# A change to a kernel

A Trainium2 kernel in raw Bass. Each change is traced through the code before it is run; then its result is given, and at the end why.

## The inputs

From the reference program:

~~~python
kernel_name = 'mk_seq_preln_d1_jaxref_r8_da3bb0'
~~~

The reference program's inputs, by name, type and shape:

~~~text
L0_attn_x: float32 [8, 512, 128]
L0_attn_Wq: float32 [128, 128]
L0_attn_bq: float32 [128]
L0_attn_Wk: float32 [128, 128]
L0_attn_bk: float32 [128]
L0_attn_Wv: float32 [128, 128]
L0_attn_bv: float32 [128]
L0_attn_Wo: float32 [128, 128]
L0_attn_bo: float32 [128]
L0_ffn_Wg_s: float32 [256, 128]
L0_ffn_Wu_s: float32 [256, 128]
L0_ffn_Wd_s: float32 [128, 256]
L0_ffn_Wg: float32 [8, 256, 128]
L0_ffn_Wu: float32 [8, 256, 128]
L0_ffn_Wd: float32 [8, 128, 256]
L0_ffn_Wr: float32 [8, 128]
L0_ffn_rb: float32 [8]
~~~

## The kernel

This version passes the check below.

~~~python
from contextlib import ExitStack
import numpy as np
import concourse.bass as bass
from concourse import mybir
ALU = mybir.AluOpType
ACT = mybir.ActivationFunctionType
F32 = mybir.dt.float32
F16 = mybir.dt.float16
U32 = mybir.dt.uint32
P = 128
ROWS, SEQ, DM = 8, 512, 128
HEADS, DK = 16, 8
GROUPS, PER = 4, 4
TT = SEQ // P
EXP, HID, CH = 9, 256, 2
ROUTED = EXP - 1
PAD = ROUTED + 6
EPS = 1e-5
GRID = 128.0
MAGIC_K, MAGIC_Q = 1.5 * 2.0 ** 15, 2.0 ** 15
KSCALE = 8.0
QSCALE = (GRID / KSCALE) * 30.0 / (np.sqrt(DK) * 2.0 * np.pi)
SIN_SCALE = -float(np.nextafter(np.float32(2.0 * np.pi / GRID), np.float32(0.0)))
XSCALE, WSCALE = 256.0, 64.0
HSCALE = 16.0
UNSCALE = 1.0 / (XSCALE * WSCALE)
DOWN_UNSCALE = 1.0 / (HSCALE * WSCALE)
HALVES = 2 * GROUPS * TT
UNITS = HALVES // 2
EARLY = 2
PIECES = EXP * CH
RING = 4
LAG = 4
LAST_SUMS = {0: 14, 2: 15}
PAIRS = HEADS // 2
SUM_ROW, BACK_ROW = 24, 25
S_COPYO, S_OUT, S_RES = 4, 4, 5
S_APPLY2, S_XT2, S_COPYX2 = 7, 8, 9
S_ROUTE, S_LOGIT, S_TANH, S_TOP = 10, 11, 12, 15
S_LN1, S_APPLY1 = 0, 2
S_NEGK = 12
S_XT1, S_COPYX1, S_Q, S_COPYQ, S_K, S_COPYK, S_V, S_COPYV = 3, 4, 7, 8, 9, 10, 11, 12
S_FFN, EVEN = 14, 13
GATE_SLOT = {13: 0, 14: 1, 15: 3, 16: 6, 17: 13}
UP_SLOT = {13: 0, 14: 2, 15: 5, 16: 6, 17: 13}
DOWN_SLOT = {12: 2, 13: 3, 14: 4, 15: 8, 16: 9, 17: 15}
G15, G16, G17 = 15, 16, 17
def part_slot(late, p, part):
    if p in late:
        return HALVES + late[p]
    return S_FFN + (3 * p + part) * (HALVES - S_FFN) // (3 * EVEN)
def parts_at(late, part):
    return [[(back, p) for back in (2, 1) for p in range(PIECES)
             if part_slot(late, p, part) == s + HALVES * (back - 1)] for s in range(HALVES)]
GATES_AT, UPS_AT, DOWNS_AT = parts_at(GATE_SLOT, 0), parts_at(UP_SLOT, 1), parts_at(DOWN_SLOT, 7)
def sine_attention_moe_kernel(nc, x, wq, bq, wk, bk, wv, bv, wo, bo, wgu, wd, wr, rb, ident, out):
    with ExitStack() as ctx:
        def sb(name, shape, dt=F32):
            return ctx.enter_context(nc.sbuf_tensor(name, shape, dt))
        def ps(name, shape):
            return ctx.enter_context(nc.psum_tensor(name, shape, F32))
        def sem(name):
            return ctx.enter_context(nc.semaphore(name))
        score = [ps(f"score{i}", [P, 2, SEQ]) for i in range(2)]
        o_ps = ps("o_ps", [P, SEQ])
        g_ps = ps("g_ps", [P, SEQ])
        u_ps = ps("u_ps", [P, SEQ])
        d_ps = ps("d_ps", [P, SEQ])
        x_all = sb("x_all", [P, ROWS * TT * DM])
        keys = [sb(f"keys{i}", [P, PAIRS, SEQ], F16) for i in range(2)]
        queries = [sb(f"queries{i}", [P, PAIRS, SEQ], F16) for i in range(2)]
        magic = sb("magic", [P, 1])
        vals = [sb(f"vals{i}", [P, TT, HEADS * 32]) for i in range(2)]
        attn = [sb(f"attn{i}", [P, PER, SEQ]) for i in range(RING)]
        wgu_f = sb("wgu_f", [P, EXP * 2 * HID])
        wgu_hi = sb("wgu_hi", [P, EXP * 2 * HID], F16)
        wgu_lo = sb("wgu_lo", [P, EXP * 2 * HID], F16)
        wd_f = sb("wd_f", [P, EXP * CH * DM])
        wd_hi = sb("wd_hi", [P, EXP * CH * DM], F16)
        wd_lo = sb("wd_lo", [P, EXP * CH * DM], F16)
        wq_s, wk_s, wv_s, wo_s, id_s = (sb(n, [P, DM]) for n in ("wq_s", "wk_s", "wv_s", "wo_s", "id_s"))
        bv_s, bo_s = sb("bv_s", [P, DM]), sb("bo_s", [P, DM])
        bq_s, bk_s, bqs, bks = (sb(n, [P, 1]) for n in ("bq_s", "bk_s", "bqs", "bks"))
        wr_s, rb_s = sb("wr_s", [P, ROUTED]), sb("rb_s", [P, ROUTED])
        stats = [sb(f"stats{i}", [P, TT, 6]) for i in range(2)]
        mv = [sb(f"mv{i}", [P, TT, 2]) for i in range(2)]
        var_eps = [sb(f"var_eps{i}", [P, TT]) for i in range(2)]
        rstd = [sb(f"rstd{i}", [P, TT]) for i in range(2)]
        xn = [sb(f"xn{i}", [P, TT, DM]) for i in range(2)]
        turn_v, turn_p = sb("turn_v", [P, 1]), sb("turn_p", [P, 1])
        minus_half = sb("minus_half", [P, TT])
        xn_t = sb("xn_t", [P, SEQ])
        qf, kf = sb("qf", [P, SEQ]), sb("kf", [P, SEQ])
        q_parts, k_parts, k_minus = (sb(n, [P, 2, SEQ], F16) for n in ("q_parts", "k_parts", "k_minus"))
        o_t = sb("o_t", [P, SEQ])
        x2_t = sb("x2_t", [P, SEQ])
        x2_hi = [sb(f"x2_hi{i}", [P, SEQ], F16) for i in range(2)]
        x2_lo = [sb(f"x2_lo{i}", [P, SEQ], F16) for i in range(2)]
        gate = [wgu_f[:, i * SEQ:(i + 1) * SEQ] for i in (0, 1)]
        hid = [wgu_f[:, i * SEQ:(i + 1) * SEQ] for i in (2, 3)]
        scaled = [wgu_f[:, i * SEQ:(i + 1) * SEQ].rearrange("p (t n) -> p t n", t=TT) for i in (4, 5)]
        acc = wgu_f[:, 6 * SEQ:7 * SEQ].rearrange("p (t n) -> p t n", t=TT)
        halves = wgu_f[:, 7 * SEQ:9 * SEQ].bitcast(F16)
        hid_hi = [halves[:, i * SEQ:(i + 1) * SEQ] for i in (0, 1)]
        hid_lo = [halves[:, i * SEQ:(i + 1) * SEQ] for i in (2, 3)]
        logit, tanh_z = sb("logit", [P, TT, ROUTED]), sb("tanh_z", [P, TT, ROUTED])
        prob, rest = sb("prob", [P, TT, PAD]), sb("rest", [P, TT, PAD])
        top8, wanted = sb("top8", [P, TT, 8]), sb("wanted", [P, TT, 8])
        weight = sb("weight", [P, TT, ROUTED])
        q_three, k_three = (nc.dram_tensor(n, (P, 3, SEQ), F16, kind="Internal").ap() for n in ("q_three", "k_three"))
        q_four, k_four = (nc.dram_tensor(n, (P, 4, SEQ), F16, kind="Internal").ap() for n in ("q_four", "k_four"))
        ld_x0, ld_x, ld_id, ld_qk, ld_wv, ld_small, ld_wo, ld_gu, ld_r = (
            sem(n) for n in ("ld_x0", "ld_x", "ld_id", "ld_qk", "ld_wv", "ld_small", "ld_wo", "ld_gu", "ld_r"))
        consts = sem("consts")
        magic_step, magic_rows = sem("magic_step"), sem("magic_rows")
        bias_ready = sem("bias_ready")
        weights_split = sem("weights_split")
        split_step = sem("split_step")
        stats_done = [sem(f"stats_done{i}") for i in range(2)]
        mv_done = [sem(f"mv_done{i}") for i in range(2)]
        var_ready = [sem(f"var_ready{i}") for i in range(2)]
        rstd_ready = [sem(f"rstd_ready{i}") for i in range(2)]
        xn_ready = [sem(f"xn_ready{i}") for i in range(2)]
        res_ready = sem("res_ready")
        xt1_done, xt_ready = sem("xt1_done"), sem("xt_ready")
        q_done, k_done, v_done = sem("q_done"), sem("k_done"), sem("v_done")
        qf_ready, kf_ready, v_ready = sem("qf_ready"), sem("kf_ready"), sem("v_ready")
        q_hi_ready, k_hi_ready = sem("q_hi_ready"), sem("k_hi_ready")
        q_split, k_split, k_negated = sem("q_split"), sem("k_split"), sem("k_negated")
        q_stored, k_stored = sem("q_stored"), sem("k_stored")
        q_loaded, k_loaded = sem("q_loaded"), sem("k_loaded")
        scored = sem("scored")
        sined = sem("sined")
        summed = sem("summed")
        o_ready, y_done, x1_done = sem("o_ready"), sem("y_done"), sem("x1_done")
        xt2_done, x2_ready, x2_hi_ready, x2_lo_ready = (sem(n) for n in ("xt2_done", "x2_ready", "x2_hi_ready", "x2_lo_ready"))
        r_done, logit_ready, tanh_ready = sem("r_done"), sem("logit_ready"), sem("tanh_ready")
        prob_ready, top_ready, wanted_ready, rest_ready, weight_ready = (
            sem(n) for n in ("prob_ready", "top_ready", "wanted_ready", "rest_ready", "weight_ready"))
        gate_done, up_done, gate_ready, hid_ready, down_done = (
            sem(n) for n in ("gate_done", "up_done", "gate_ready", "hid_ready", "down_done"))
        hid_hi_ready, hid_split = sem("hid_hi_ready"), sem("hid_split")
        scaled_ready = sem("scaled_ready")
        acc_added = sem("acc_added")
        acc_free = sem("acc_free")
        def x_row(b):
            return x_all[:, bass.ds(b * (TT * DM), TT * DM)]
        def x_tile(b, t):
            return x_all[:, bass.ds(b * (TT * DM) + t * DM, DM)]
        block = ctx.enter_context(nc.Block())
        def held(eng, value):
            return value if isinstance(value, int) else eng.snap(value)
        class Has:
            def __init__(self, b):
                loop = not isinstance(b, int)
                self.first = not loop and b == 0
                self.attend = loop or b < ROWS
                self.next = loop or b + 1 < ROWS
                self.prev = loop or 1 <= b
                self.prev2 = loop or 2 <= b
            def back(self, n):
                return self.prev if n == 1 else self.prev2
        def first_pieces(j, p):
            return p < 2 and isinstance(j, int) and j == 0
        def steps(eng, prologue, step, epilogue):
            prologue()
            step(0, 0, Has(0))
            step(1, 1, Has(1))
            with eng.Fori(0, (ROWS - 4) // 2) as i:
                step(i * 2 + 2, 0, Has(i))
                step(i * 2 + 3, 1, Has(i))
            for b in range(ROWS - 2, ROWS + 1):
                step(b, b % 2, Has(b))
            epilogue()
        @block.sync
        def _(sync):
            x_tiles = x.rearrange("b (t p) d -> p b t d", p=P)
            out_rows = out.rearrange("b (t p) d -> b p t d", p=P)
            def load_x(b):
                sync.dma_start(x_row(b).rearrange("p (t d) -> p t d", t=TT), x_tiles[:, b]).then_inc(ld_x if b else ld_x0, 16)
            load_x(0)
            sync.dma_start(id_s[:, :], ident).then_inc(ld_id, 16)
            sync.dma_start(wk_s[:, :], wk).then_inc(ld_qk, 16)
            sync.dma_start(bk_s[:, :], bk).then_inc(ld_qk, 16)
            sync.dma_start(wq_s[:, :], wq).then_inc(ld_qk, 16)
            sync.dma_start(bq_s[:, :], bq).then_inc(ld_qk, 16)
            sync.dma_start(wv_s[:, :], wv).then_inc(ld_wv, 16)
            sync.dma_start(bv_s[:, :], bv.partition_broadcast(P)).then_inc(ld_small, 16)
            sync.dma_start(bo_s[:, :], bo.partition_broadcast(P)).then_inc(ld_small, 16)
            sync.dma_start(rb_s[:, :], rb.partition_broadcast(P)).then_inc(ld_small, 16)
            sync.dma_start(wr_s[:, :], wr).then_inc(ld_r, 16)
            load_x(1)
            def store_q(split_count):
                sync.wait_ge(q_split, split_count)
                hi, lo = (q_parts[:, i:i + 1, :] for i in range(2))
                twice = lambda part: part.broadcast_to([P, 2, SEQ])
                sync.dma_start(q_four[:, 0:2], twice(hi)).then_inc(q_stored, 16)
                sync.dma_start(q_four[:, 2:4], twice(lo)).then_inc(q_stored, 16)
                sync.dma_start(q_three[:, 0:2], twice(hi)).then_inc(q_stored, 16)
                sync.dma_start(q_three[:, 2:3], lo).then_inc(q_stored, 16)
            def store_k(split_count):
                sync.wait_ge(k_split, split_count)
                sync.dma_start(k_three[:, 0:2], k_parts[:, :, :]).then_inc(k_stored, 16)
                sync.dma_start(k_three[:, 2:3], k_parts[:, 0:1, :]).then_inc(k_stored, 16)
                sync.wait_ge(k_negated, split_count)
                sync.dma_start(k_four[:, 0:2], k_minus[:, :, :]).then_inc(k_stored, 16)
                sync.dma_start(k_four[:, 2:4], k_minus[:, :, :]).then_inc(k_stored, 16)
            def load_heads(tile, three, four, loaded):
                for i in range(2):
                    for row, n, dram in ((0, 3, three), (32, 4, four)):
                        heads = dram.rearrange("(j i d) g t -> i (d g) j t", j=PAIRS, i=2)
                        row += 64 * i
                        sync.dma_start(tile[row:row + DK * n, :, :], heads[i]).then_inc(loaded, 16)
            def load_queries(par, stored_count):
                sync.wait_ge(q_stored, stored_count)
                load_heads(queries[par], q_three, q_four, q_loaded)
            def load_keys(par, stored_count):
                sync.wait_ge(k_stored, stored_count)
                load_heads(keys[par], k_three, k_four, k_loaded)
            def prepare(n, par):
                split_count, stored_count = held(sync, n + 1), held(sync, n * 64 + 64)
                store_q(split_count)
                load_queries(par, stored_count)
                store_k(split_count)
                load_keys(par, stored_count)
            def store(j):
                row, count = held(sync, j), held(sync, j * ROUTED + ROUTED)
                sync.wait_ge(acc_added, count)
                sync.dma_start(out_rows[bass.ds(row, 1)].rearrange("a p t d -> p (a t) d"), acc[:, :, :]).then_inc(acc_free, 16)
            def prologue():
                store_k(1)
                store_q(1)
                sync.wait_ge(magic_rows, 2)
                load_keys(0, 64)
                load_queries(0, 64)
                sync.dma_start(wgu_f[:, :].rearrange("p (e c) -> p e c", e=EXP),
                               wgu.rearrange("e p c -> p e c")).then_inc(ld_gu, 16)
                for b in range(2, ROWS):
                    load_x(b)
                sync.dma_start(wo_s[:, :], wo).then_inc(ld_wo, 16)
                sync.dma_start(wd_f[:, :].rearrange("p (e c n) -> p e c n", e=EXP, c=CH),
                               wd.rearrange("e (c p) n -> p e c n", p=P)).then_inc(acc_free, 16)
            def step(b, par, has):
                if has.next:
                    if has.first:
                        sync.wait_ge(magic_rows, 4)
                    prepare(b + 1, 1 - par)
                if has.prev2:
                    store(b - 2)
            def epilogue():
                store(ROWS - 1)
                sync.wait_ge(acc_free, 16 * ROWS + 16)
                sync.wait_ge(q_stored, 64 * ROWS)
                sync.wait_ge(k_stored, 64 * ROWS)
            steps(sync, prologue, step, epilogue)
        @block.tensor
        def _(pe):
            def transposes(n, which, bank):
                pe.wait_ge(xn_ready[which], n + 1)
                for t in range(TT):
                    mm = pe.transpose(bank[:, t * P:(t + 1) * P], xn[which][:, t, :], id_s[:, :])
                return mm
            def xt1(n, prev2):
                if prev2:
                    pe.wait_ge(hid_ready, (n - 3) * PIECES + G15)
                transposes(n, 0, u_ps).then_inc(xt1_done, 1)
            def project_q(n, has):
                pe.wait_ge(xt_ready, n + 1)
                if has and has.prev2:
                    pe.wait_ge(gate_ready, (n - 3) * PIECES + G16 + 1)
                elif has and has.prev:
                    pe.wait_ge(x1_done, n - 1)
                elif has:
                    pe.wait_ge(v_ready, n)
                pe.matmul(g_ps[:, :], wq_s[:, :], xn_t[:, :], start=True, stop=True).then_inc(q_done, 1)
            def project_k(n):
                pe.wait_ge(qf_ready, n + 1)
                pe.matmul(g_ps[:, :], wk_s[:, :], xn_t[:, :], start=True, stop=True).then_inc(k_done, 1)
            def project_v(n, read):
                pe.wait_ge(read, n + 1)
                for t in range(TT):
                    mm = pe.matmul(g_ps[:, t * P:(t + 1) * P], xn_t[:, t * P:(t + 1) * P], wv_s[:, :],
                                   start=True, stop=True)
                mm.then_inc(v_done, 1)
            def scores(b, par, u, first):
                j, kt, h = u // 2 // TT, u // 2 % TT, u % 2
                if u == 0:
                    pe.wait_ge(q_loaded, b * 64 + 64)
                    pe.wait_ge(k_loaded, b * 64 + 64)
                if not (first and u < 2):
                    pe.wait_ge(sined, b * HALVES + u - 1)
                for i in range(2):
                    rows = slice(64 * i, 64 * i + 64)
                    mm = pe.matmul(score[h][:, i, :], keys[par][rows, 2 * j + h, kt * P:(kt + 1) * P],
                                   queries[par][rows, 2 * j + h, :], start=True, stop=True)
                mm.then_inc(scored, 1)
            def sum_values(b, par, k, first):
                j, kt = k // TT, k % TT
                pe.wait_ge(sined, b * HALVES + 2 * k + 2)
                if k == 0:
                    pe.wait_ge(v_ready, b + 1)
                    if not first:
                        pe.wait_ge(o_ready, b)
                for a in range(PER):
                    h = (j * PER + a) * 32
                    mm = pe.matmul(o_ps[32 * a:32 * a + 32, :], vals[par][:, kt, h:h + 32], attn[k % RING][:, a, :],
                                   start=(k == 0), stop=(k == UNITS - 1))
                mm.then_inc(summed, 1)
            def project_out(j, prev2):
                pe.wait_ge(o_ready, j + 1)
                if prev2:
                    pe.wait_ge(gate_ready, (j - 1) * PIECES + G15 + 1)
                else:
                    pe.wait_ge(v_ready, j + 2)
                for t in range(TT):
                    mm = pe.matmul(g_ps[:, t * P:(t + 1) * P], o_t[:, t * P:(t + 1) * P], wo_s[:, :],
                                   start=True, stop=True)
                mm.then_inc(y_done, 1)
            def xt2(j, prev2):
                if prev2:
                    pe.wait_ge(hid_ready, (j - 1) * PIECES + G16 + 1)
                transposes(j, 1, u_ps).then_inc(xt2_done, 1)
            def route(j):
                pe.wait_ge(x2_ready, j + 1)
                pe.wait_ge(x2_hi_ready, j + 1)
                for t in range(TT):
                    mm = pe.matmul(u_ps[:, t * ROUTED:(t + 1) * ROUTED], x2_t[:, t * P:(t + 1) * P], wr_s[:, :],
                                   start=True, stop=True)
                mm.then_inc(r_done, 1)
            def times_x2(bank, w, x):
                pe.matmul(bank[:, :], wgu_hi[:, w:w + P], x2_hi[x][:, :], start=True, stop=False)
                pe.matmul(bank[:, :], wgu_hi[:, w:w + P], x2_lo[x][:, :], start=False, stop=False)
                return pe.matmul(bank[:, :], wgu_lo[:, w:w + P], x2_hi[x][:, :], start=False, stop=True)
            def gate_product(b, par, back, p, has):
                j = b - back
                if p == 0:
                    pe.wait_ge(x2_lo_ready, j + 1)
                if p == G16 and has.prev:
                    pe.wait_ge(x1_done, b)
                if has.next and (p == G17 or (p == 0 and not has.prev2)):
                    pe.wait_ge(v_ready, b + 2)
                if p or has.prev2:
                    pe.wait_ge(gate_ready, j * PIECES + p)
                w = (p // CH) * 2 * HID + p % CH * P
                times_x2(g_ps, w, (par + back) % 2).then_inc(gate_done, 1)
            def up_product(b, par, back, p, has):
                j = b - back
                if p == G15 and has.next:
                    pe.wait_ge(xt_ready, b + 2)
                if has.prev and (p == G17 or (p == 0 and not has.prev2)):
                    pe.wait_ge(logit_ready, b)
                if p or has.prev2:
                    pe.wait_ge(hid_ready, j * PIECES + p)
                w = (p // CH) * 2 * HID + HID + p % CH * P
                times_x2(u_ps, w, (par + back) % 2).then_inc(up_done, 1)
            def down(j, p, has):
                e, c = p // CH, p % CH
                pe.wait_ge(hid_split, j * PIECES + p + 1)
                if c == 0 and (e or has.prev2):
                    pe.wait_ge(scaled_ready, j * EXP + e)
                w = slice(p * DM, p * DM + DM)
                for t in range(TT):
                    o, h = slice(t * P, t * P + P), slice(t * P, t * P + P)
                    pe.matmul(d_ps[:, o], hid_hi[p % 2][:, h], wd_hi[:, w],
                              start=(c == 0 and t == 0), stop=False, skip_group_check=True)
                    pe.matmul(d_ps[:, o], hid_hi[p % 2][:, h], wd_lo[:, w], start=False, stop=False, skip_group_check=True)
                    mm = pe.matmul(d_ps[:, o], hid_lo[p % 2][:, h], wd_hi[:, w], start=False,
                                   stop=(c == CH - 1 and t == TT - 1), skip_group_check=True)
                mm.then_inc(down_done, 1)
            def prologue():
                pe.wait_ge(ld_id, 16)
                xt1(0, False)
                pe.wait_ge(ld_qk, 64)
                pe.wait_ge(xt_ready, 1)
                pe.matmul(d_ps[:, :], wk_s[:, :], xn_t[:, :], start=True, stop=True).then_inc(k_done, 1)
                project_q(0, None)
                pe.wait_ge(ld_wv, 16)
                project_v(0, qf_ready)
            def gates(b, par, s, has):
                for back, p in GATES_AT[s]:
                    if has.back(back):
                        gate_product(b, par, back, p, has)
            def ups(b, par, s, has):
                for back, p in UPS_AT[s]:
                    if has.back(back):
                        up_product(b, par, back, p, has)
            def downs(b, s, has):
                for back, p in DOWNS_AT[s]:
                    if has.back(back):
                        down(b - back, p, has)
            def step(b, par, has):
                if isinstance(b, int) and b == 1:
                    for q in (ld_wo, acc_free, ld_r):
                        pe.wait_ge(q, 16)
                    pe.wait_ge(weights_split, 2 * EXP)
                for s in range(HALVES):
                    if has.attend:
                        scores(b, par, s, has.first)
                    if s % 2 == 0 and s >= LAG and has.attend:
                        sum_values(b, par, (s - LAG) // 2, has.first)
                    if s in LAST_SUMS and has.prev:
                        sum_values(b - 1, 1 - par, LAST_SUMS[s], False)
                    gates(b, par, s, has)
                    ups(b, par, s, has)
                    downs(b, s, has)
                    if has.prev:
                        if s == S_OUT:
                            project_out(b - 1, has.prev2)
                        if s == S_XT2:
                            xt2(b - 1, has.prev2)
                        if s == S_ROUTE:
                            route(b - 1)
                    if has.next:
                        if s == S_XT1:
                            xt1(b + 1, has.prev2)
                        if s == S_Q:
                            project_q(b + 1, has)
                        if s == S_K:
                            project_k(b + 1)
                        if s == S_V:
                            project_v(b + 1, kf_ready)
            def epilogue():
                b, has = ROWS + 1, Has(ROWS + 1)
                has.prev = False
                for s in range(S_FFN + 2):
                    gates(b, b % 2, s, has)
                    ups(b, b % 2, s, has)
                    downs(b, s, has)
            steps(pe, prologue, step, epilogue)
        @block.scalar
        def _(act):
            def copy_xt(n, first):
                act.wait_ge(xt1_done, n + 1)
                if not first:
                    act.wait_ge(v_done, n)
                act.activation(xn_t[:, :], u_ps[:, :], ACT.Copy).then_inc(xt_ready, 1)
            def scale_q(n, first):
                act.wait_ge(q_done, n + 1)
                if not first:
                    act.wait_ge(q_split, n)
                act.activation(qf[:, :], g_ps[:, :], ACT.Identity, bias=bqs[:, 0:1], scale=float(QSCALE)).then_inc(qf_ready, 1)
            def scale_k(n, first, bank):
                act.wait_ge(k_done, n + 1)
                if not first:
                    act.wait_ge(k_split, n)
                act.activation(kf[:, :], bank[:, :], ACT.Identity, bias=bks[:, 0:1], scale=KSCALE).then_inc(kf_ready, 1)
            def sine(b, u, first):
                k = u // 2
                act.wait_ge(scored, b * HALVES + u + 1)
                if not (first and k < RING):
                    act.wait_ge(summed, b * UNITS + k - RING + 1)
                act.activation(attn[k % RING][:, 2 * (u % 2):2 * (u % 2) + 2, :], score[u % 2][:, :, :], ACT.Sin,
                               scale=SIN_SCALE).then_inc(sined, 1)
            def copy_o(j):
                act.wait_ge(summed, j * UNITS + UNITS)
                act.activation(o_t[:, :], o_ps[:, :], ACT.Copy).then_inc(o_ready, 1)
            def copy_x2(j, x):
                act.wait_ge(xt2_done, j + 1)
                act.activation(x2_t[:, :], u_ps[:, :], ACT.Copy, scale=XSCALE).then_inc(x2_ready, 1)
                act.activation(x2_hi[x][:, :], u_ps[:, :], ACT.Copy, scale=XSCALE).then_inc(x2_hi_ready, 1)
            def tanh_half(j):
                act.wait_ge(logit_ready, j + 1)
                act.activation(tanh_z[:, :, :], logit[:, :, :], ACT.Tanh, scale=0.5).then_inc(tanh_ready, 1)
            def silu(j, p):
                act.wait_ge(gate_done, j * PIECES + p + 1)
                if p >= 2:
                    act.wait_ge(hid_ready, j * PIECES + p - 1)
                act.activation(gate[p % 2][:, :], g_ps[:, :], ACT.Silu, scale=UNSCALE).then_inc(gate_ready, 1)
            def prologue():
                act.preload_act_table(ACT.Silu)
                act.wait_ge(ld_qk, 64)
                act.activation(bqs[:, :], bq_s[:, :], ACT.Copy, scale=float(QSCALE)).then_inc(bias_ready, 1)
                act.activation(bks[:, :], bk_s[:, :], ACT.Copy, scale=KSCALE).then_inc(bias_ready, 1)
                act.wait_ge(bias_ready, 2)
                copy_xt(0, True)
                scale_k(0, True, d_ps)
                act.wait_ge(kf_ready, 1)
                act.activation(k_parts[:, 0, :], kf[:, :], ACT.Copy).then_inc(k_hi_ready, 1)
                scale_q(0, True)
                act.wait_ge(qf_ready, 1)
                act.activation(q_parts[:, 0, :], qf[:, :], ACT.Copy).then_inc(q_hi_ready, 1)
            def silus(b, s, has):
                for back, p in GATES_AT[s]:
                    if has.back(back):
                        silu(b - back, p)
            def step(b, par, has):
                for s in range(HALVES):
                    if has.attend:
                        sine(b, s, has.first)
                    silus(b, s, has)
                    if has.prev:
                        if s == S_COPYO:
                            copy_o(b - 1)
                        if s == S_COPYX2:
                            copy_x2(b - 1, 1 - par)
                        if s == S_TANH:
                            tanh_half(b - 1)
                    if has.next:
                        if s == S_COPYX1:
                            copy_xt(b + 1, False)
                        if s == S_COPYQ:
                            scale_q(b + 1, False)
                        if s == S_COPYK:
                            scale_k(b + 1, False, g_ps)
            def epilogue():
                b, has = ROWS + 1, Has(ROWS + 1)
                has.prev = False
                for s in range(S_FFN + 2):
                    silus(b, s, has)
            steps(act, prologue, step, epilogue)
        @block.vector
        def _(dve):
            def turn_after(signal, count):
                dve.wait_ge(signal, count)
                dve.memset(turn_v[:, :], 0.0)
            def norm_stats(n, which):
                for t in range(TT):
                    ins = dve.bn_stats(stats[which][:, t, :], x_tile(n, t))
                ins.then_inc(stats_done[which], 1)
                turn_after(stats_done[which], n + 1)
                for t in range(TT):
                    ins = dve.bn_aggr(mv[which][:, t, :], stats[which][:, t, :])
                ins.then_inc(mv_done[which], 1)
                dve.wait_ge(mv_done[which], n + 1)
                dve.tensor_scalar(var_eps[which][:, :], mv[which][:, :, 1], EPS, None, ALU.add).then_inc(var_ready[which], 1)
            def norm_apply(n, which, first):
                dve.wait_ge(rstd_ready[which], n + 1)
                if which == 0 and not first:
                    dve.wait_ge(xt1_done, n)
                for t in range(TT):
                    ins = dve.tensor_scalar(xn[which][:, t, :], x_tile(n, t), mv[which][:, t, 0:1],
                                            rstd[which][:, t:t + 1], ALU.subtract, ALU.mult)
                ins.then_inc(xn_ready[which], 1)
            def place_v(n, par):
                dve.wait_ge(v_done, n + 1)
                for t in range(TT):
                    src = g_ps[:, t * P:(t + 1) * P].rearrange("p (a j d) -> p a j d", a=PER, j=GROUPS)
                    bias = bv_s[:, :].rearrange("p (a j d) -> p a j d", a=PER, j=GROUPS)
                    base = vals[par][:, t, :]
                    dst = bass.AP(base.tensor, base.offset, [base.ap[0], [32, PER], [PER * 32 + DK, GROUPS], [1, DK]])
                    ins = dve.tensor_tensor(dst, src, bias, ALU.add)
                ins.then_inc(v_ready, 1)
            def negate_k(n, first):
                dve.wait_ge(k_split, n + 1)
                if not first:
                    dve.wait_ge(k_stored, n * 64)
                dve.tensor_scalar(k_minus[:, :, :], k_parts[:, :, :], -1.0, None, ALU.mult).then_inc(k_negated, 1)
            def magic_queries(par):
                return dve.memset(queries[par][:, :, :].rearrange("p h t -> p (h t)"), MAGIC_Q)
            def magic_keys(par):
                return dve.tensor_copy(keys[par][:, :, :].rearrange("p h t -> p (h t)"),
                                       magic[:, 0:1].broadcast_to([P, PAIRS * SEQ]))
            def residual(j):
                dve.wait_ge(y_done, j + 1)
                dve.wait_ge(res_ready, j + 1)
                dve.tensor_tensor(x_row(j), g_ps[:, :], x_row(j), ALU.add).then_inc(x1_done, 1)
                turn_after(x1_done, j + 1)
            def split_x2(j, x):
                dve.wait_ge(x2_hi_ready, j + 1)
                dve.tensor_tensor(x2_lo[x][:, :], x2_t[:, :], x2_hi[x][:, :], ALU.subtract).then_inc(x2_lo_ready, 1)
            def logits(j):
                dve.wait_ge(r_done, j + 1)
                bias = rb_s[:, :].unsqueeze(1).broadcast_to([P, TT, ROUTED])
                dve.scalar_tensor_tensor(out=logit[:, :, :], in0=u_ps[:, 0:TT * ROUTED].rearrange("p (t e) -> p t e", t=TT),
                                         scalar=1.0 / XSCALE, in1=bias, op0=ALU.mult, op1=ALU.add).then_inc(logit_ready, 1)
            def top_two(j):
                dve.wait_ge(tanh_ready, j + 1)
                dve.tensor_scalar(prob[:, :, 0:ROUTED], tanh_z[:, :, :], 0.5 * DOWN_UNSCALE, 0.5 * DOWN_UNSCALE, ALU.mult, ALU.add).then_inc(prob_ready, 1)
                turn_after(prob_ready, j + 1)
                for t in range(TT):
                    ins = dve.max(top8[:, t, :], prob[:, t, 0:ROUTED])
                ins.then_inc(top_ready, 1)
                dve.wait_ge(top_ready, j + 1)
                dve.tensor_copy(wanted[:, :, 0:2], top8[:, :, 0:2]).then_inc(wanted_ready, 1)
                turn_after(wanted_ready, j + 1)
                for t in range(TT):
                    ins = dve.match_replace(rest[:, t, :], wanted[:, t, :], prob[:, t, :], 0.0)
                ins.then_inc(rest_ready, 1)
                dve.wait_ge(rest_ready, j + 1)
                dve.tensor_tensor(weight[:, :, :], prob[:, :, 0:ROUTED], rest[:, :, 0:ROUTED], ALU.subtract).then_inc(weight_ready, 1)
            def hidden(j, p):
                dve.wait_ge(up_done, j * PIECES + p + 1)
                dve.wait_ge(gate_ready, j * PIECES + p + 1)
                if not first_pieces(j, p):
                    dve.wait_ge(hid_split, j * PIECES + p - 1)
                dve.scalar_tensor_tensor(out=hid[p % 2][:, :], in0=u_ps[:, :], scalar=UNSCALE * HSCALE, in1=gate[p % 2][:, :],
                                         op0=ALU.mult, op1=ALU.mult).then_inc(hid_ready, 1)
            def weigh(j, e):
                dve.wait_ge(down_done, j * PIECES + CH * (e + 1))
                d = d_ps[:, :].rearrange("p (t n) -> p t n", t=TT)
                if e == 0:
                    dve.wait_ge(acc_free, j * 16 + 16)
                    dve.scalar_tensor_tensor(out=acc[:, :, :].rearrange("p t n -> p (t n)"), in0=d_ps[:, :], scalar=DOWN_UNSCALE,
                                             in1=x_row(j), op0=ALU.mult, op1=ALU.add).then_inc(scaled_ready, 1)
                    return
                if e > 2:
                    dve.wait_ge(acc_added, j * ROUTED + e - 2)
                if e == 1:
                    dve.wait_ge(weight_ready, j + 1)
                w = weight[:, :, e - 1:e].broadcast_to([P, TT, DM])
                dve.tensor_tensor(scaled[e % 2][:, :, :], d, w, ALU.mult).then_inc(scaled_ready, 1)
            def hiddens(b, s, has):
                for back, p in UPS_AT[s]:
                    if has.back(back):
                        hidden(b - back, p)
                for back, p in DOWNS_AT[s]:
                    if has.back(back) and p % CH == CH - 1:
                        weigh(b - back, p // CH)
            def prologue():
                dve.wait_ge(ld_x0, 16)
                norm_stats(0, 0)
                norm_apply(0, 0, True)
                magic_queries(0).then_inc(magic_rows, 1)
                dve.wait_ge(ld_id, 16)
                dve.tensor_tensor(magic[:, :], id_s[:, SUM_ROW:SUM_ROW + 1], id_s[:, 64 + SUM_ROW:64 + SUM_ROW + 1], ALU.add).then_inc(magic_step, 1)
                dve.wait_ge(magic_step, 1)
                dve.tensor_tensor(magic[:, :], magic[:, :], id_s[:, BACK_ROW:BACK_ROW + 1], ALU.subtract).then_inc(magic_step, 1)
                dve.wait_ge(magic_step, 2)
                dve.tensor_tensor(magic[:, :], magic[:, :], id_s[:, 64 + BACK_ROW:64 + BACK_ROW + 1], ALU.subtract).then_inc(magic_step, 1)
                dve.wait_ge(magic_step, 3)
                dve.tensor_scalar(magic[:, :], magic[:, :], MAGIC_K, None, ALU.mult).then_inc(magic_step, 1)
                dve.wait_ge(magic_step, 4)
                magic_keys(0).then_inc(magic_rows, 1)
                for name, full, hi_ready, done in ((k_parts, kf, k_hi_ready, k_split), (q_parts, qf, q_hi_ready, q_split)):
                    dve.wait_ge(hi_ready, 1)
                    dve.tensor_tensor(name[:, 1, :], full[:, :], name[:, 0, :], ALU.subtract).then_inc(done, 1)
                negate_k(0, True)
                magic_queries(1).then_inc(magic_rows, 1)
                magic_keys(1).then_inc(magic_rows, 1)
                dve.wait_ge(ld_small, 48)
                dve.wait_ge(consts, 1)
                place_v(0, 0)
            def step(b, par, has):
                if has.first or (isinstance(b, int) and b == 1):
                    dve.wait_ge(ld_x, 16 if has.first else 16 * (ROWS - 1))
                for s in range(HALVES):
                    hiddens(b, s, has)
                    if has.prev:
                        if s == S_RES:
                            residual(b - 1)
                            norm_stats(b - 1, 1)
                        if s == S_APPLY2:
                            norm_apply(b - 1, 1, False)
                        if s == S_COPYX2:
                            split_x2(b - 1, 1 - par)
                        if s == S_LOGIT:
                            logits(b - 1)
                        if s == S_TOP:
                            top_two(b - 1)
                    if has.next:
                        if s == S_LN1:
                            norm_stats(b + 1, 0)
                        if s == S_APPLY1:
                            norm_apply(b + 1, 0, False)
                        if s == S_NEGK:
                            negate_k(b + 1, False)
                        if s == S_COPYV:
                            place_v(b + 1, 1 - par)
            def epilogue():
                b, has = ROWS + 1, Has(ROWS + 1)
                has.prev = False
                for s in range(S_FFN + 2):
                    hiddens(b, s, has)
            steps(dve, prologue, step, epilogue)
        @block.gpsimd
        def _(pool):
            def turn():
                pool.tensor_tensor(turn_p[:, :], minus_half[:, 0:1], minus_half[:, 0:1], ALU.add)
            def inv_sqrt(n, which):
                pool.wait_ge(var_ready[which], n + 1)
                pool.tensor_tensor(rstd[which][:, :], var_eps[which][:, :], minus_half[:, :], ALU.pow).then_inc(rstd_ready[which], 1)
            def add_bo(n):
                pool.wait_ge(xn_ready[0], n + 1)
                row = x_row(n).rearrange("p (t d) -> p t d", t=TT)
                pool.tensor_tensor(row, row, bo_s[:, :].unsqueeze(1).broadcast_to([P, TT, DM]), ALU.add).then_inc(res_ready, 1)
            def split(n, halves, full, ready, hi_ready, done, stored_):
                pool.wait_ge(ready, n + 1)
                pool.wait_ge(stored_, n * 64)
                turn()
                pool.tensor_scalar(halves[:, 0, :], full[:, :], 1.0, 1.0, ALU.mult, ALU.mult).then_inc(hi_ready, 1)
                pool.wait_ge(hi_ready, n + 1)
                pool.tensor_tensor(halves[:, 1, :], full[:, :], halves[:, 0, :], ALU.subtract).then_inc(done, 1)
            def split_weights(step, full, hi, lo):
                pool.tensor_scalar(full, full, WSCALE, 1.0, ALU.mult, ALU.mult).then_inc(split_step, 1)
                pool.wait_ge(split_step, 2 * step + 1)
                pool.tensor_scalar(hi, full, 1.0, 1.0, ALU.mult, ALU.mult).then_inc(split_step, 1)
                pool.wait_ge(split_step, 2 * step + 2)
                pool.tensor_tensor(lo, full, hi, ALU.subtract).then_inc(weights_split, 1)
            def split_expert(e):
                own = slice(e * 2 * HID, (e + 1) * 2 * HID)
                split_weights(2 * e, wgu_f[:, own], wgu_hi[:, own], wgu_lo[:, own])
                if e == 0:
                    pool.wait_ge(acc_free, 16)
                own = slice(e * CH * DM, (e + 1) * CH * DM)
                split_weights(2 * e + 1, wd_f[:, own], wd_hi[:, own], wd_lo[:, own])
            def split_hidden(b, s, has):
                for back, p in UPS_AT[s]:
                    j = b - back
                    if not has.back(back):
                        continue
                    pool.wait_ge(hid_ready, j * PIECES + p + 1)
                    if not first_pieces(j, p):
                        pool.wait_ge(down_done, j * PIECES + p - 1)
                    turn()
                    pool.tensor_scalar(hid_hi[p % 2][:, :], hid[p % 2][:, :], 1.0, 1.0, ALU.mult, ALU.mult).then_inc(hid_hi_ready, 1)
                    pool.wait_ge(hid_hi_ready, j * PIECES + p + 1)
                    pool.tensor_tensor(hid_lo[p % 2][:, :], hid[p % 2][:, :], hid_hi[p % 2][:, :], ALU.subtract).then_inc(hid_split, 1)
            def add_experts(b, s, has):
                for back, p in DOWNS_AT[s]:
                    e, j = p // CH, b - back
                    if not has.back(back) or p % CH != CH - 1 or e == 0:
                        continue
                    pool.wait_ge(scaled_ready, j * EXP + e + 1)
                    if e > 1:
                        pool.wait_ge(acc_added, j * ROUTED + e - 1)
                    pool.tensor_tensor(acc[:, :, :], acc[:, :, :], scaled[e % 2][:, :, :], ALU.add).then_inc(acc_added, 1)
            def prologue():
                pool.memset(minus_half[:, :], -0.5)
                pool.memset(wanted[:, :, :], -1.0)
                pool.memset(prob[:, :, :], -1.0)
                pool.memset(vals[0][:, :, :], 0.0).then_inc(consts, 1)
                pool.wait_ge(consts, 1)
                inv_sqrt(0, 0)
                pool.memset(vals[1][:, :, :], 0.0).then_inc(consts, 1)
                pool.wait_ge(ld_small, 48)
                add_bo(0)
            def step(b, par, has):
                for s in range(HALVES):
                    split_hidden(b, s, has)
                    add_experts(b, s, has)
                    if has.prev and s == S_RES:
                        inv_sqrt(b - 1, 1)
                    if has.next:
                        if s == S_LN1:
                            inv_sqrt(b + 1, 0)
                        if s == S_COPYQ:
                            split(b + 1, q_parts, qf, qf_ready, q_hi_ready, q_split, q_stored)
                        if s == S_COPYK:
                            split(b + 1, k_parts, kf, kf_ready, k_hi_ready, k_split, k_stored)
                            add_bo(b + 1)
                    if has.first and s in (S_LN1, S_COPYK):
                        if s == S_LN1:
                            pool.wait_ge(ld_gu, 16)
                        for e in range(EARLY) if s == S_LN1 else range(EARLY, EXP):
                            split_expert(e)
            def epilogue():
                b, has = ROWS + 1, Has(ROWS + 1)
                has.prev = False
                for s in range(S_FFN + 2):
                    split_hidden(b, s, has)
                    add_experts(b, s, has)
            steps(pool, prologue, step, epilogue)
def kernel(L0_attn_x, L0_attn_Wq, L0_attn_bq, L0_attn_Wk, L0_attn_bk, L0_attn_Wv, L0_attn_bv, L0_attn_Wo, L0_attn_bo,
           L0_ffn_Wg_s, L0_ffn_Wu_s, L0_ffn_Wd_s, L0_ffn_Wg, L0_ffn_Wu, L0_ffn_Wd, L0_ffn_Wr, L0_ffn_rb):
    import concourse.bacc as _bacc
    from concourse.bass_utils import run_bass_kernel_spmd as _run
    order = np.arange(DM).reshape(PER, GROUPS, DK).transpose(1, 0, 2).reshape(-1)
    gate = np.concatenate([np.asarray(L0_ffn_Wg_s)[None], np.asarray(L0_ffn_Wg)]).transpose(0, 2, 1)
    up = np.concatenate([np.asarray(L0_ffn_Wu_s)[None], np.asarray(L0_ffn_Wu)]).transpose(0, 2, 1)
    down = np.concatenate([np.asarray(L0_ffn_Wd_s)[None], np.asarray(L0_ffn_Wd)]).transpose(0, 2, 1)
    arrays = {
        "x": np.asarray(L0_attn_x),
        "wq": np.asarray(L0_attn_Wq)[order].T, "bq": np.asarray(L0_attn_bq)[order].reshape(DM, 1),
        "wk": np.asarray(L0_attn_Wk)[order].T, "bk": np.asarray(L0_attn_bk)[order].reshape(DM, 1),
        "wv": np.asarray(L0_attn_Wv).T, "bv": np.asarray(L0_attn_bv),
        "wo": np.asarray(L0_attn_Wo).T, "bo": np.asarray(L0_attn_bo),
        "wgu": np.concatenate([gate, up], axis=2), "wd": down,
        "wr": np.asarray(L0_ffn_Wr).T, "rb": np.asarray(L0_ffn_rb),
        "ident": np.eye(P, dtype=np.float32),
    }
    nc = _bacc.Bacc("TRN2", target_bir_lowering=False, num_devices=1)
    arrays = {f"in_{n}": np.ascontiguousarray(a) for n, a in arrays.items()}
    args = [nc.dram_tensor(n, a.shape, mybir.dt.from_np(a.dtype), kind="ExternalInput").ap() for n, a in arrays.items()]
    out = nc.dram_tensor("out", (ROWS, SEQ, DM), F32, kind="ExternalOutput").ap()
    sine_attention_moe_kernel(nc, *args, out)
    return _run(nc, [arrays], core_ids=[0]).results[0]["out"]
~~~

## The check

Each version is built for the chip and then run in the instruction-level simulator with its race detector on. The run must end, and the outputs must be finite and agree with the reference within bounds. A version can fail by a data race, a semaphore race, a deadlock, NaN or inf, wrong values, a read of memory that it has not written, or a refusal by the build. The simulator fills memory that was never written with NaN and refuses most reads of bytes that still belong to an earlier tile. The race detector takes semaphore waits and drains, with what follows from them, as order. Queue order serves between TensorE's matmuls and transposes, except in the row-tile case below; on another engine it does not order a compute instruction's write after an earlier compute instruction's read, whatever the distance. It also counts as data races, when nothing orders them, two engines on one PSUM bank and 32-partition quadrant, reads included; two matmuls from different row tiles of one tiling mode into one bank and quadrant; and two Pool instructions in which different Q7 cores both read or both write the same 16 partitions, the cores being counted from each operand's start partition. A wait on an engine's compute instruction covers its earlier compute instructions. Most reads of SBUF or PSUM bytes last written under another tensor's name are refused, padding included.

## Change 1, to the kernel above

~~~diff
--- before.py
+++ after.py
@@ -17,7 +17,7 @@
 PAD = ROUTED + 6
 EPS = 1e-5
 GRID = 128.0
-MAGIC_K, MAGIC_Q = 1.5 * 2.0 ** 15, 2.0 ** 15
+MAGIC = 1.5 * 2.0 ** 30
 KSCALE = 8.0
 QSCALE = (GRID / KSCALE) * 30.0 / (np.sqrt(DK) * 2.0 * np.pi)
 SIN_SCALE = -float(np.nextafter(np.float32(2.0 * np.pi / GRID), np.float32(0.0)))
@@ -33,7 +33,6 @@
 LAG = 4
 LAST_SUMS = {0: 14, 2: 15}
 PAIRS = HEADS // 2
-SUM_ROW, BACK_ROW = 24, 25
 S_COPYO, S_OUT, S_RES = 4, 4, 5
 S_APPLY2, S_XT2, S_COPYX2 = 7, 8, 9
 S_ROUTE, S_LOGIT, S_TANH, S_TOP = 10, 11, 12, 15
@@ -69,7 +68,6 @@
         x_all = sb("x_all", [P, ROWS * TT * DM])
         keys = [sb(f"keys{i}", [P, PAIRS, SEQ], F16) for i in range(2)]
         queries = [sb(f"queries{i}", [P, PAIRS, SEQ], F16) for i in range(2)]
-        magic = sb("magic", [P, 1])
         vals = [sb(f"vals{i}", [P, TT, HEADS * 32]) for i in range(2)]
         attn = [sb(f"attn{i}", [P, PER, SEQ]) for i in range(RING)]
         wgu_f = sb("wgu_f", [P, EXP * 2 * HID])
@@ -112,7 +110,7 @@
         ld_x0, ld_x, ld_id, ld_qk, ld_wv, ld_small, ld_wo, ld_gu, ld_r = (
             sem(n) for n in ("ld_x0", "ld_x", "ld_id", "ld_qk", "ld_wv", "ld_small", "ld_wo", "ld_gu", "ld_r"))
         consts = sem("consts")
-        magic_step, magic_rows = sem("magic_step"), sem("magic_rows")
+        rounded, reduced = sem("rounded"), sem("reduced")
         bias_ready = sem("bias_ready")
         weights_split = sem("weights_split")
         split_step = sem("split_step")
@@ -230,7 +228,6 @@
             def prologue():
                 store_k(1)
                 store_q(1)
-                sync.wait_ge(magic_rows, 2)
                 load_keys(0, 64)
                 load_queries(0, 64)
                 sync.dma_start(wgu_f[:, :].rearrange("p (e c) -> p e c", e=EXP),
@@ -242,8 +239,6 @@
                                wd.rearrange("e (c p) n -> p e c n", p=P)).then_inc(acc_free, 16)
             def step(b, par, has):
                 if has.next:
-                    if has.first:
-                        sync.wait_ge(magic_rows, 4)
                     prepare(b + 1, 1 - par)
                 if has.prev2:
                     store(b - 2)
@@ -290,10 +285,18 @@
                 if not (first and u < 2):
                     pe.wait_ge(sined, b * HALVES + u - 1)
                 for i in range(2):
-                    rows = slice(64 * i, 64 * i + 64)
+                    rows = slice(64 * i, 64 * i + 3 * DK)
                     mm = pe.matmul(score[h][:, i, :], keys[par][rows, 2 * j + h, kt * P:(kt + 1) * P],
-                                   queries[par][rows, 2 * j + h, :], start=True, stop=True)
+                                   queries[par][rows, 2 * j + h, :], start=True, stop=False, skip_group_check=True)
                 mm.then_inc(scored, 1)
+            def subtract_scores(b, par, u):
+                j, kt, h = u // 2 // TT, u // 2 % TT, u % 2
+                pe.wait_ge(rounded, b * HALVES + u + 1)
+                for i in range(2):
+                    rows = slice(64 * i + 32, 64 * i + 64)
+                    mm = pe.matmul(score[h][:, i, :], keys[par][rows, 2 * j + h, kt * P:(kt + 1) * P],
+                                   queries[par][rows, 2 * j + h, :], start=False, stop=True, skip_group_check=True)
+                mm.then_inc(reduced, 1)
             def sum_values(b, par, k, first):
                 j, kt = k // TT, k % TT
                 pe.wait_ge(sined, b * HALVES + 2 * k + 2)
@@ -403,6 +406,8 @@
                     gates(b, par, s, has)
                     ups(b, par, s, has)
                     downs(b, s, has)
+                    if has.attend:
+                        subtract_scores(b, par, s)
                     if has.prev:
                         if s == S_OUT:
                             project_out(b - 1, has.prev2)
@@ -446,7 +451,7 @@
                 act.activation(kf[:, :], bank[:, :], ACT.Identity, bias=bks[:, 0:1], scale=KSCALE).then_inc(kf_ready, 1)
             def sine(b, u, first):
                 k = u // 2
-                act.wait_ge(scored, b * HALVES + u + 1)
+                act.wait_ge(reduced, b * HALVES + u + 1)
                 if not (first and k < RING):
                     act.wait_ge(summed, b * UNITS + k - RING + 1)
                 act.activation(attn[k % RING][:, 2 * (u % 2):2 * (u % 2) + 2, :], score[u % 2][:, :, :], ACT.Sin,
@@ -545,11 +550,9 @@
                 if not first:
                     dve.wait_ge(k_stored, n * 64)
                 dve.tensor_scalar(k_minus[:, :, :], k_parts[:, :, :], -1.0, None, ALU.mult).then_inc(k_negated, 1)
-            def magic_queries(par):
-                return dve.memset(queries[par][:, :, :].rearrange("p h t -> p (h t)"), MAGIC_Q)
-            def magic_keys(par):
-                return dve.tensor_copy(keys[par][:, :, :].rearrange("p h t -> p (h t)"),
-                                       magic[:, 0:1].broadcast_to([P, PAIRS * SEQ]))
+            def round_turns(b, u):
+                dve.wait_ge(scored, b * HALVES + u + 1)
+                dve.tensor_scalar(score[u % 2][:, :, :], score[u % 2][:, :, :], MAGIC, MAGIC, ALU.add, ALU.subtract).then_inc(rounded, 1)
             def residual(j):
                 dve.wait_ge(y_done, j + 1)
                 dve.wait_ge(res_ready, j + 1)
@@ -610,23 +613,10 @@
                 dve.wait_ge(ld_x0, 16)
                 norm_stats(0, 0)
                 norm_apply(0, 0, True)
-                magic_queries(0).then_inc(magic_rows, 1)
-                dve.wait_ge(ld_id, 16)
-                dve.tensor_tensor(magic[:, :], id_s[:, SUM_ROW:SUM_ROW + 1], id_s[:, 64 + SUM_ROW:64 + SUM_ROW + 1], ALU.add).then_inc(magic_step, 1)
-                dve.wait_ge(magic_step, 1)
-                dve.tensor_tensor(magic[:, :], magic[:, :], id_s[:, BACK_ROW:BACK_ROW + 1], ALU.subtract).then_inc(magic_step, 1)
-                dve.wait_ge(magic_step, 2)
-                dve.tensor_tensor(magic[:, :], magic[:, :], id_s[:, 64 + BACK_ROW:64 + BACK_ROW + 1], ALU.subtract).then_inc(magic_step, 1)
-                dve.wait_ge(magic_step, 3)
-                dve.tensor_scalar(magic[:, :], magic[:, :], MAGIC_K, None, ALU.mult).then_inc(magic_step, 1)
-                dve.wait_ge(magic_step, 4)
-                magic_keys(0).then_inc(magic_rows, 1)
                 for name, full, hi_ready, done in ((k_parts, kf, k_hi_ready, k_split), (q_parts, qf, q_hi_ready, q_split)):
                     dve.wait_ge(hi_ready, 1)
                     dve.tensor_tensor(name[:, 1, :], full[:, :], name[:, 0, :], ALU.subtract).then_inc(done, 1)
                 negate_k(0, True)
-                magic_queries(1).then_inc(magic_rows, 1)
-                magic_keys(1).then_inc(magic_rows, 1)
                 dve.wait_ge(ld_small, 48)
                 dve.wait_ge(consts, 1)
                 place_v(0, 0)
@@ -634,6 +624,8 @@
                 if has.first or (isinstance(b, int) and b == 1):
                     dve.wait_ge(ld_x, 16 if has.first else 16 * (ROWS - 1))
                 for s in range(HALVES):
+                    if has.attend:
+                        round_turns(b, s)
                     hiddens(b, s, has)
                     if has.prev:
                         if s == S_RES:
~~~

### Trace

**Step 1. The hunks in order.**
- Constants: `MAGIC_K, MAGIC_Q` become `MAGIC = 1.5 * 2.0 ** 30`, and `SUM_ROW`, `BACK_ROW` go.
- The SBUF tensor `magic` [128, 1] goes.
- Semaphores `magic_step`, `magic_rows` become `rounded`, `reduced`.
- Sync: the waits `magic_rows` 2 and 4 go.
- PE `scores`: rows 64i..64i+63 become 64i..64i+23, with `stop=False`.
- PE `subtract_scores`: new, rows 64i+32..64i+63, `start=False`, waits `rounded`, increments `reduced`.
- PE `step`: `subtract_scores(b, par, s)` goes after `downs`.
- ACT `sine`: waits `reduced` instead of `scored`.
- DVE: `magic_queries`, `magic_keys` go. `round_turns` is new and works in place on `score[u % 2]`.
- DVE prologue: the magic fills and the `ld_id` wait go.
- DVE `step`: `round_turns(b, s)` opens each slot.

**Step 2. Rows read and their writers.** `load_heads` writes 24 rows at 0 and at 64, and 32 rows at 32 and at 96. The new matmuls read 0..23, 64..87, 32..63 and 96..127. Rows 24..31 and 88..95 were formerly filled by the magic fills and are no longer read. Every byte read is loaded under `q_loaded` and `k_loaded` at `b * 64 + 64`, waited on at u = 0.

**Step 3. Removed waits.** `magic_rows` ordered the DVE fills before the load DMAs into `keys` and `queries`. The fills are gone, so nothing remains to order. The DVE wait on `ld_id` protected reads of `id_s`. DVE no longer reads it, and PE has its own `pe.wait_ge(ld_id, 16)`.

**Step 4. Arithmetic.** In [2^30, 2^31) an fp32 step is 128, equal to `GRID`. Adding and subtracting `MAGIC` rounds the score to a multiple of 128. The four products with `k_minus` then subtract the score, leaving round(s) − s, with the negative `SIN_SCALE` as before. Does the accumulation land on the DVE-written value? The PSUM page of the Trainium skill says that DVE writes neither set nor clear the written bits. The `start=True` matmul set them over all 128 partitions × 512 columns, so `start=False` adds. Each i has its own 2 KiB bank.

**Step 5. Operand legality.** `round_turns` has one PSUM input and an fp32 PSUM output, which VectorE may have. Row starts 0, 32, 64 and 96 are legal row tiles. Both matmuls of a group carry `skip_group_check=True`.

**Step 6. Bank order on `score[h]`.** The sequence is: the scores matmul increments `scored`, DVE waits for it and increments `rounded`, PE waits and increments `reduced`, and ACT waits and increments `sined`. `scores` at u waits for `sined` ≥ 32b + u − 1, which covers sine u − 2, the last user of that bank pair. The different row tiles (0 against 32, 64 against 96) in one bank are separated by the `rounded` wait. This chain has no race.

**Step 7. The new loop between queues.** Each slot s now has these orders:
- PE: `scores(s)`, `sum_values`, last sums, gates, ups, downs, `subtract_scores(s)`, then the projections.
- ACT: `sine(s)` first, held until `reduced` reaches 32b + s + 1, then silus, `copy_o` and the rest.
- DVE: `round_turns(s)` first, then its other work.

So nothing that PE issues before `subtract_scores(s)` may wait for ACT work placed after `sine(s)` in the same slot. Each such wait has to be tested.

**Step 8. Step b = 0.** `sum_values(0, par, 0, first)` at s = 4 skips `o_ready` because `first` is true. It waits for `sined` ≥ 2, supplied by slots 0 and 1. `xt1(1)` is in slot 3 and `copy_xt` in slot 4. `project_q` is in slot 7 and `scale_q` in slot 8. `project_k` (9) needs `qf_ready` from slot 8, and `project_v` (11) needs `kf_ready` from slot 10. All of these PE calls sit after `subtract_scores`. The step completes: `rounded`, `reduced` and `sined` can reach 32.

**Step 9. FFN waits.** A gate piece waits for the previous silu, which is in an earlier slot. The late gates are at 0, 1, 3, 6 and 13; the early ones start at 14, 15, 16, 18. A down piece comes after its up piece: p = 0 has up 14 and down 17, p = 12 has up 31 and down 34, and p = 17 has up 13 and down 15 of the later step. `G15`'s up product in slot 5 needs `xt_ready` from ACT slot 4. `G16`'s gate in slot 6 needs `x1_done` from DVE slot 5. `G17` in slot 13 needs `v_ready` from DVE slot 12. None of these depends on same-slot ACT work.

**Step 10. Step b = 1, slot 4.** `LAST_SUMS` gives unit 14 of step 0 at s = 0 and unit 15 at s = 2. Hence `summed` reaches 16, all that `copy_o(0)` needs. At s = 4 PE issues `scores(1, par, 4)`, then `sum_values(b, par, (s - LAG) // 2, has.first)` with k = 0 and `first` false. That call reaches `pe.wait_ge(o_ready, b)`, so it needs `o_ready` ≥ 1.

The only source of `o_ready` is `copy_o(0)`, called on ACT at `s == S_COPYO`, which is 4, after `sine(b, s, has.first)` in the same slot. `sine(1, 4)` now waits for `reduced` ≥ 32 + 4 + 1 = 37. PE has issued `subtract_scores` for slots 0..3 of step 1, so `reduced` is 36. The 37th increment comes from `subtract_scores(1, par, 4)`, which stands after `sum_values` in PE's program, behind the blocked wait.

Could ACT pass its wait and run `copy_o` early? Each engine has one instruction stream, and a wait at its head holds what follows. Could PE pass its own? Its reorder window only pulls LDWEIGHTS forward, and the wait precedes the matmuls in the stream.

The cycle is: PE `sum_values(1, k = 0)` waits for ACT `copy_o(0)`, which is behind `sine(1, 4)`, which waits for PE `subtract_scores(1, 4)`, which is behind `sum_values`. Before the change `sine(1, 4)` needed `scored` = 37, already given earlier in the slot.

**Step 11. Remaining places.** DVE finishes `round_turns(1, 4)` and stops at slot 5 on `scored` 38, so it cannot break the cycle. The `queries` and `keys` reloads follow `q_done` and `k_done` of the next block, which cover the older subtract matmuls. No race shows there.

**Step 12. Weighing.** The cycle in step 10 is independent of timing and is reached at the second row, after a clean first one. No earlier race, unwritten read or wrong value was found, and the outputs are not completed. The forecast is a deadlock on `o_ready` against `reduced`.

Verdict before the run: it deadlocks (chance of passing: 3 in 100).

### Result

The version deadlocked.

~~~text
DeadlockException: Deadlock detected!
simulate(): machine quiescent with 27 timeline(s) still parked — deadlock:
  Core 0: PE waits for ACT, ACT waits for PE.
  The program has branches, so an instruction said to be still to come may never run.
  Core 0: PE is stuck at I-603 (Matmult, kernel.py:309): o_ready (Sem146) is 0 and must be >= 1. ACT I-4876 (Activation, kernel.py:461) would add 1, but comes 2 instructions after I-4873, where ACT is stuck; 5 more instructions would add to it.
  Core 0: ACT is stuck at I-4873 (EventSemaphore, just before kernel.py:457): reduced (Sem111) is 36 and must b
~~~

## Trying a fix

Step 10 found it: PE's stuck `o_ready` wait (0, needs 1) is `sum_values(1, k = 0)`; ACT's `reduced` at 36 is `sine(1, 4)`, which stands before `copy_o(0)`. The copy must precede that sine; slot 3 suffices, since unit 15 is summed in slot 2.

~~~diff
--- before.py
+++ after.py
@@ -34,5 +34,5 @@
 LAST_SUMS = {0: 14, 2: 15}
 PAIRS = HEADS // 2
-S_COPYO, S_OUT, S_RES = 4, 4, 5
+S_COPYO, S_OUT, S_RES = 3, 4, 5
 S_APPLY2, S_XT2, S_COPYX2 = 7, 8, 9
 S_ROUTE, S_LOGIT, S_TANH, S_TOP = 10, 11, 12, 15
~~~

In slot 3, `sine(b, 3)` and the silu of piece 15 need only PE work of slot 3 or earlier, so `o_ready` arrives before slot 4 needs it. The `summed` wait still covers the last write of `o_ps` and the older read of `o_t`. A recount of the remaining PE waits finds no second cycle. The risk left is in unreached rows: an unseen race or a rounding difference in the scores. Chance of passing: 87 in 100.

The patched version passed the check.

The pass confirms that every row completes in bounds with the copy in slot 3; the patched version was not run on a chip. "Need only PE work" leaves out DVE: `reduced` for slot 3 depends on `round_turns(b, 3)`, and the silu of piece 15 also waits for `hid_ready` of piece 13, from slot 0. Neither closes a cycle. The patch cures the cycle and keeps the change. It gives up one slot between the last sum and `copy_o`. "The copy must precede that sine" is too strong: by the code, calling `subtract_scores(b, par, s)` before `sum_values` would also break this cycle, but no run tested that.

## Why change 1 failed

The deciding rule comes from the code and the message: a circular wait between two in-order instruction streams. The semaphore values follow from program order, so a chip would hang as well. Before the change `sine` waited on `scored`, which PE raised at the start of its slot, ahead of `sum_values`, so ACT could always go on to `copy_o`.

The trace in hindsight. Step 10 decided it, and the message shows both waits. Recounting the slots in steps 8, 9 and 11 (late pieces, 38 for `scored`, projection slots) finds them right. The failing run settles that the cycle is met first and that PE gets through the first row. The pass of the patched version supports steps 2 to 6 on rows, rounding and accumulation, in the simulator only. No step rested on left-out lines.

To carry over. When a change inserts a cross-engine round trip into each slot of a software pipeline, list every wait that the producer issues before its new increment, and check that none is met, directly or through another engine, by work the consumer queues behind its new wait, from the second row on as well as in the first.
